# A change to a kernel

A Trainium2 kernel in raw Bass for eight cores. Each change is traced through the code before it is run; then its result is given, and at the end why.

## The inputs

The reference program's inputs, by name, type and shape, before any split over the cores:

~~~text
L0_attn_a_x: float32 [8, 2048, 1024]
L0_attn_a_Wq: float32 [1024, 1024]
L0_attn_a_Wk: float32 [1024, 1024]
L0_attn_a_Wv: float32 [1024, 1024]
L0_attn_b_norm1_w: float32 [1024]
L0_attn_b_Wq: float32 [1024, 1024]
L0_attn_b_Wk: float32 [1024, 1024]
L0_attn_b_Wv: float32 [1024, 1024]
L0_attn_b_beta_w: float32 [1024, 1]
L0_attn_b_beta_b: float32 [1]
L0_attn_b_Wo: float32 [1024, 1024]
L0_attn_b_alpha_logit: float32 [1024]
L0_attn_b_norm2_w: float32 [1024]
L0_attn_b_w_gate: float32 [1024, 2048]
L0_attn_b_w_up: float32 [1024, 2048]
L0_attn_b_w_down: float32 [2048, 1024]
L0_ffn_w_router: float32 [1024]
L0_ffn_W1: float32 [1024, 4096]
L0_ffn_b1: float32 [4096]
L0_ffn_W2: float32 [4096, 1024]
L0_ffn_b2: float32 [1024]
~~~

## The kernel

This version passes the check below. Parts that the changes do not touch are left out, as marked.

~~~python
import numpy as np
import ml_dtypes
from contextlib import ExitStack
import concourse.bass as bass
import concourse.mybir as mybir
from concourse.bass_utils import run_bass_kernel_spmd
F32 = mybir.dt.float32
BF16 = mybir.dt.bfloat16
I32 = mybir.dt.int32
AF = mybir.ActivationFunctionType
ALU = mybir.AluOpType
AX = mybir.AxisListType.X
BF = ml_dtypes.bfloat16
P = 128
B = 8
T = 2048
D = 1024
# ... lines 18 to 21 left out
NT = T // P
ND = D // P
# ... lines 24 to 31 left out
def build_consts():
    c = {}
    c['ident16'] = np.eye(P, dtype=np.float32).astype(BF)
# ... lines 35 to 37 left out
    ii = np.arange(P)[None, :]
# ... lines 39 to 57 left out
SIGNALS = [
# ... lines 59 to 76 left out
    [('a_ld6', 128), ('ab_vscan', 32)],
    [('ab_vcast', 32)],
    [('a_ld7', 128), ('ab_kmm', 32)],
    [('a_ownln', 16), ('ab_kev', 32)],
    [('a_owntr', 16), ('ab_dgmm', 4)],
    [('a_ownev', 16), ('ab_ssv', 1)],
    [('a_qmm', 16), ('ab_P0', 4)],
    [('a_qev', 16), ('ab_wos', 1)],
    [('a_stat', 32), ('ab_pmm', 64)],
    [('a_coef', 32), ('ab_pev', 64)],
    [('a_diag', 112), ('ab_invT', 4)],
    [('a_ymm', 64), ('ab_invTe', 4)],
    [('a_z', 16)],
    [('a_ysum', 16), ('ab_invA', 24)],
    [('a_ytr', 16), ('ab_invAe', 24)],
    [('a_yev', 16), ('ab_invC', 24)],
# ... lines 93 to 108 stand in the diff
    [('ab_wev1', 15)],
    [('ab_umm0', 16)],
    [('ab_umm1', 16)],
    [('ab_uev0', 16)],
    [('ab_uev1', 16)],
    [('ab_omm', 16)],
    [('ab_oev', 16)],
    [('ab_xl', 16)],
    [('ab_xt0', 16)],
    [('ab_xt1', 16)],
    [('ab_xt2', 16)],
    [('ab_xt3', 16)],
    [('ab_xt4', 16)],
    [('ab_xt5', 16)],
    [('ab_xt6', 16)],
    [('ab_xt7', 16)],
# ... lines 125 to 198 left out
class Mem:
# ... lines 200 to 202 left out
    def sb(self, name, shape, dtype):
        return self.es.enter_context(self.nc.sbuf_tensor(name, list(shape), dtype))
    def ps(self, name, shape, dtype=F32):
        return self.es.enter_context(self.nc.psum_tensor(name, list(shape), dtype))
# ... lines 207 to 227 left out
def emit(b, consts, cD, wD, x_all, out, sel_dram, upd_dram, y_dram):
# ... lines 229 to 237 left out
    def sem(name):
        return handles[name]
    def at(name, count):
        return bases[name] + count
# ... lines 242 to 247 left out
    cS = {}
    for nm, arr in consts.items():
        dt = BF16 if arr.dtype == BF else F32
        cS[nm] = b.sb('cs_' + nm, arr.shape, dt)
# ... lines 252 to 297 left out
        at_.update(onehot=at_['sdg'], rowv=at_['sdg'] + 4, prm=at_['sdg'] + 5)
    MOD_SHAPE.update(onehot=((P, NT * P), BF16), rowv=((P, 16 * NT), BF16), prm=((P, 18 * NT), F32))
# ... lines 300 to 322 left out
        ii = v.scalar_tensor_tensor(out=dot_scrs[inv][i % 2], in0=x_tok[:, tt * D:(tt + 1) * D], scalar=1.0, in1=r_bcs[inv][:, :],
                                    op0=ALU.mult, op1=ALU.mult, accum_out=m_dot[:, tt:tt + 1])
# ... lines 325 to 327 left out
    def emit_attn_a():
# ... lines 329 to 370 left out
        def attn_a_sync(s):
# ... lines 372 to 390 left out
            for side in range(2):
                tt = ND - 1 + side * (NT // 2)
                s.dma_start(out=x_last[:, side * D:(side + 1) * D], in_=x_all[0, tt * P:(tt + 1) * P, :]).then_inc(sem('a_xlast'), 16)
        @blk.gpsimd
        def attn_a_gpsimd(g):
# ... lines 396 to 422 left out
            def state_product(c, side):
                tt = c + side * (NT // 2)
                sc = s_fm[:, (c % 2) * T:(c % 2 + 1) * T]
                g.tensor_tensor(out=x_tok[:, tt * D:(tt + 1) * D], in0=x_tok[:, tt * D:(tt + 1) * D],
                                in1=sc[:, side::2], op=ALU.mult).then_inc(sem('a_prod'), 1)
            def add_x(i):
                c, side = divmod(i, 2)
                tt = c + side * (NT // 2)
                g.wait_ge(sem('a_prod'), at('a_prod', i + 1))
# ... lines 432 to 435 left out
            for c in range(ND - 1):
                g.wait_ge(sem('a_scan'), at('a_scan', 2 * c + 2))
                for side in range(2):
                    if c + side >= 2:
                        g.wait_ge(sem('a_dots'), at('a_dots', 2 * (c - 1) + side))
                    state_product(c, side)
                    add_x(2 * c + side)
# ... lines 443 to 448 left out
        def attn_a_scalar(s):
            def stats(gi):
                js = [j for j in range(4) if 4 * (gi % 2) + j not in DVE_STATS]
                s.drain()
                for q, j in enumerate(js):
# ... lines 454 to 456 left out
                    s.activation(out=scr_s[:, q * D:(q + 1) * D], in_=x_tile(n), func=AF.Identity, scale=1.0 / (32.0 * D),
                                 accum_out=mv[:, 2 * n:2 * n + 1])
                s.drain()
                for q, j in enumerate(js):
# ... lines 461 to 464 left out
            def own_norm(tt):
# ... lines 466 to 468 left out
                s.activation(out=onmr[:, tt:tt + 1], in_=nmean[:, tt:tt + 1], func=AF.Identity, scale=orst[:, tt:tt + 1])
# ... lines 470 to 472 left out
                s.activation(out=ownln[:, :], in_=x_tile(B * tt), func=AF.Identity, scale=orst[:, tt:tt + 1],
                             bias=onmr[:, tt:tt + 1]).then_inc(sem('a_ownln'), 1)
            def z_scale(tt):
# ... lines 476 to 479 left out
                s.activation(out=z_of(tt), in_=x_tile(n), func=AF.Identity, scale=coef[:, n:n + 1]).then_inc(sem('a_z'), 1)
            def q_evict(tt):
# ... lines 482 to 484 left out
                for h in range(2):
                    ii = s.activation(out=x_tok[:, tt * D + h * 512:tt * D + (h + 1) * 512],
                                      in_=qps[:, h * 512:(h + 1) * 512], func=AF.Identity)
                ii.then_inc(sem('a_qev'), 1)
            for k, dt in enumerate((2, 3, 6, 7)):
# ... lines 490 to 493 left out
                ii = s.activation(out=scr_s[:, k % 3 * D:(k % 3 + 1) * D], in_=wv32[:, dt * D:(dt + 1) * D], func=AF.Identity,
# ... lines 495 to 507 left out
            for i in (*range(NT - 3), NT - 2, NT - 3, NT - 1):
                c, side = divmod(i, 2)
                tt = c + side * (NT // 2)
# ... lines 511 to 516 left out
                s.activation(out=scr_s[:, 0:D], in_=x_tok[:, tt * D:(tt + 1) * D], func=AF.Identity, scale=1.0 / (32.0 * D),
                             accum_out=ag2[:, 2 * tt:2 * tt + 1])
                s.drain()
                s.activation(out=scr_s[:, D:2 * D], in_=x_tok[:, tt * D:(tt + 1) * D], func=AF.Square, scale=-1.0 / 32.0,
                             bias=ag2[:, 2 * tt:2 * tt + 1], accum_out=ag2[:, 2 * tt + 1:2 * tt + 2]).then_inc(sem('a_tstat'), 1)
        @blk.tensor
        def attn_a_tensor(t):
# ... lines 524 to 543 left out
            def own_transpose(tt):
# ... lines 545 to 547 left out
                for dt in range(ND):
                    ii = t.transpose(out=trq[:, dt * P:(dt + 1) * P], in_=ownln[:, dt * P:(dt + 1) * P],
                                     identity=cS['ident16'][:, :])
# ... lines 551 to 553 left out
                    t.wait_ge(sem('a_wq'), at('a_wq', 16))
# ... lines 555 to 564 left out
            def y_transpose(tt):
# ... lines 566 to 568 left out
                for dt in range(ND):
                    ii = t.transpose(out=try_[:, dt * P:(dt + 1) * P], in_=y16[:, dt * P:(dt + 1) * P],
                                     identity=cS['ident16'][:, :])
# ... lines 572 to 603 left out
        def attn_a_vector(v):
# ... lines 605 to 609 left out
            def tiles(gi):
                for j in range(4):
# ... lines 612 to 622 left out
                    elif j == 1:
# ... lines 624 to 697 left out
            def router_dot(i):
                c, side = divmod(i, 2)
                tt = c + side * (NT // 2)
                v.wait_ge(sem(f'a_xadd{i % 4}'), at(f'a_xadd{i % 4}', 16 * (i // 4 + 1)))
                return router_dot_tile(v, 0, tt, i)
            for c in range(ND):
                sc = s_fm[:, (c % 2) * T:(c % 2 + 1) * T]
                if c >= 2:
                    v.wait_ge(sem('a_prod'), at('a_prod', 2 * (c - 1)))
# ... lines 707 to 720 left out
            for side in range(2):
                tt = ND - 1 + side * (NT // 2)
                v.tensor_tensor(out=x_tok[:, tt * D:(tt + 1) * D], in0=x_tok[:, tt * D:(tt + 1) * D],
                                in1=s_fm[:, T + side:2 * T:2], op=ALU.mult)
                v.drain()
                v.tensor_tensor(out=x_tok[:, tt * D:(tt + 1) * D], in0=x_tok[:, tt * D:(tt + 1) * D],
                                in1=x_last[:, side * D:(side + 1) * D], op=ALU.add).then_inc(sem('a_xsum'), 1)
# ... lines 728 to 732 left out
    def xn_block(s, tb):
# ... lines 734 to 738 left out
        s.activation(out=rows.bitcast(F32)[:, :].rearrange('p (tt e) -> p tt e', tt=4)[:, :, 512], in_=m_score[:, 4 * tb:4 * tb + 4], func=AF.Identity)
        for tt in range(4 * tb, 4 * tb + 4):
            s.activation(out=rows[:, tt % 4 * SELW:tt % 4 * SELW + D], in_=x_tok[:, tt * D:(tt + 1) * D], func=AF.Identity,
# ... lines 742 to 767 left out
    NORM_GROUPS = [(0, 4), (4, 6), (6, 8), (8, 12), (12, 16)]
# ... lines 769 to 774 left out
    def norm_group_roots(v, g):
        lo, hi = NORM_GROUPS[g]
        n = hi - lo
        v.drain()
        for tt in range(lo, hi):
            v.bn_aggr(ag2[:, 2 * tt:2 * tt + 2], bn12[:, 12 * tt:12 * tt + 12])
        v.drain()
        var = ag2[:, 2 * lo + 1:2 * hi:2]
        v.tensor_scalar(out=ab_v8[:, 2 * lo:2 * lo + n], in0=var, scalar1=1e-05, scalar2=None, op0=ALU.add)
        v.tensor_scalar(out=ab_v8[:, 2 * lo + n:2 * hi], in0=var, scalar1=1.0 + 1e-06, scalar2=1e-11, op0=ALU.mult, op1=ALU.add)
        v.drain()
        v.reciprocal(out=ab_rec8[:, 2 * lo:2 * hi], in_=ab_v8[:, 2 * lo:2 * hi]).then_inc(sem('ab_rec'), 1)
    def norm_sqrt(s, g):
        lo, hi = NORM_GROUPS[g]
        s.wait_ge(sem('ab_rec'), at('ab_rec', g + 1))
        s.activation(out=ab_sq8[:, 2 * lo:2 * hi], in_=ab_rec8[:, 2 * lo:2 * hi], func=AF.Sqrt).then_inc(sem('ab_sq'), 1)
    def norm_scales(v, g):
        lo, hi = NORM_GROUPS[g]
        n = hi - lo
        v.wait_ge(sem('ab_sq'), at('ab_sq', g + 1))
        mean = ag2[:, 2 * lo:2 * hi:2]
        v.tensor_copy(asc[:, lo:hi], ab_sq8[:, 2 * lo + n:2 * hi])
        v.scalar_tensor_tensor(out=bsc[:, lo:hi], in0=mean, scalar=-1.0, in1=ab_sq8[:, 2 * lo + n:2 * hi],
                               op0=ALU.mult, op1=ALU.mult).then_inc(sem('ab_asc'), 1)
        v.tensor_copy(ab_s1[:, lo:hi], ab_sq8[:, 2 * lo:2 * lo + n])
        v.scalar_tensor_tensor(out=ab_nb[:, lo:hi], in0=mean, scalar=-1.0, in1=ab_sq8[:, 2 * lo:2 * lo + n],
# ... lines 801 to 804 left out
    def h_transpose(t, tt):
# ... lines 806 to 808 left out
        for dt in range(ND):
            ii = t.transpose(out=htr[tt % 2][:, dt * P:(dt + 1) * P], in_=m_rot[tt % 2][:, dt * P:(dt + 1) * P],
                             identity=cS['ident16'][:, :])
# ... lines 812 to 818 left out
    def emit_mod(inv):
        V = f'v{inv}_'
# ... lines 821 to 832 left out
        row_done = [48 + max(u for u, (rt, h) in enumerate(downs[3]) if rt == r) + 1 for r in range(8)]
# ... lines 834 to 930 left out
        def mod_vector(v):
            if inv == 0:
                v.wait_ge(sem('a_tstat'), at('a_tstat', NT))
# ... lines 934 to 965 left out
            def rank_late():
                for J in range(NT - 4, NT):
                    jl = J - (NT - 4)
                    v.tensor_scalar(out=cmp_late[:, jl * 12 * P:(jl + 1) * 12 * P], in0=rank_bc[:, 0:12 * P], scalar1=m_score[:, J:J + 1],
                                    scalar2=None, op0=ALU.is_ge, op1=ALU.add, accum_out=m_a1[:, J:J + 1]).then_inc(sem(V + 'cmp'), 1)
                v.wait_ge(sem(V + 'bc'), at(V + 'bc', 1))
                for J in range(NT - 4, NT):
                    jl = J - (NT - 4)
                    ii = v.scalar_tensor_tensor(out=cmp_[:, (4 * jl + jl) * P:(4 * jl + jl + 1) * P], in0=bc[:, J * P:(J + 1) * P],
                                                scalar=m_score[:, J:J + 1], in1=cS['mask_gt'][:, :], op0=ALU.is_ge, op1=ALU.mult,
                                                accum_out=m_a2[:, J:J + 1])
                    if jl > 0:
                        ii = v.tensor_scalar(out=cmp_[:, 4 * jl * P:(4 * jl + jl) * P], in0=bc[:, 12 * P:J * P], scalar1=m_score[:, J:J + 1],
# ... lines 979 to 1081 left out
        def mod_scalar(s):
# ... lines 1083 to 1092 left out
            for tt in range(NT if inv == 0 else 0):
                s.activation(out=xn[:, tt * SELW:tt * SELW + D], in_=x_tok[:, tt * D:(tt + 1) * D], func=AF.Identity,
                             scale=st['rstd'][:, tt:tt + 1], bias=st['nmr'][:, tt:tt + 1]).then_inc(sem(V + 'xn'), 1)
            for tt in range(NT):
                s.activation(out=x_tok[:, tt * D:(tt + 1) * D], in_=x_tok[:, tt * D:(tt + 1) * D], func=AF.Identity,
                             scale=st['rstd1'][:, tt:tt + 1], bias=st['nmr'][:, tt:tt + 1]).then_inc(sem(V + 'xln'), 1)
            s.wait_ge(sem('ld_fb1'), at('ld_fb1', 16))
            for q, u, ft, r0, w in ((q, u, *unit) for q in range(NQ4) for u, unit in enumerate(ups[q])):
# ... lines 1101 to 1109 left out
                if q == 1 and u >= 8:
                    rt = u - 8
                    s.wait_ge(sem(V + 'h2ev'), at(V + 'h2ev', 2 * rt + 2))
                    s.activation(out=acc[:, rt * D:(rt + 1) * D], in_=acc[:, rt * D:(rt + 1) * D], func=AF.Identity,
                                 scale=w_sel[:, rt:rt + 1]).then_inc(sem(V + 'scl'), 1)
        @blk.tensor
        def mod_tensor(t):
# ... lines 1117 to 1124 left out
            def late_sums():
# ... lines 1126 to 1133 left out
                for J in range(NT - 4, NT):
                    jl = J - (NT - 4)
                    t.wait_ge(sem(V + 'cmp'), at(V + 'cmp', J + 1))
                    for I in range(12):
                        t.matmul(rk[:, J * 16 + I:J * 16 + I + 1], lhsT=cmp_late[:, (jl * 12 + I) * P:(jl * 12 + I + 1) * P],
                                 rhs=cS['ones16'][:, :], start=True, stop=True)
                for J in range(NT - 4, NT):
                    jl = J - (NT - 4)
                    t.wait_ge(sem(V + 'cmp'), at(V + 'cmp', J + 5))
                    for I in range(jl + 1):
                        ii = t.matmul(rk[:, J * 16 + 12 + I:J * 16 + 13 + I], lhsT=cmp_[:, (4 * jl + I) * P:(4 * jl + I + 1) * P],
# ... lines 1145 to 1168 left out
            def sel_transpose(c):
# ... lines 1170 to 1172 left out
                for dt in range(ND):
                    ii = t.transpose(out=selps[c % 2][:, dt * P:(dt + 1) * P], in_=sel_tok[:, c * SELW + dt * P:c * SELW + (dt + 1) * P],
                                     identity=cS['ident16'][:, :])
# ... lines 1176 to 1230 left out
    es_mtr.enter_context(nc.psum_tensor('ab_mpad', [P, T], F32))
    mtr = [es_mtr.enter_context(nc.psum_tensor(f'ab_mtr{i}', [P, D], BF16)) for i in range(2)]
    es_mtr.close()
    def m_group_sums(v, lo, hi):
        v.drain()
        for tt in range(lo, hi):
            v.bn_aggr(ag2[:, 2 * tt:2 * tt + 2], bn12[:, 12 * tt:12 * tt + 12])
        v.drain()
        v.tensor_tensor(out=ab_ms[:, lo:hi], in0=ag2[:, 2 * lo:2 * hi:2], in1=ag2[:, 2 * lo:2 * hi:2], op=ALU.mult)
        v.drain()
        v.scalar_tensor_tensor(out=ab_ms[:, lo:hi], in0=ag2[:, 2 * lo + 1:2 * hi:2], scalar=1e-06, in1=ab_ms[:, lo:hi],
                               op0=ALU.add, op1=ALU.add)
        v.drain()
        v.reciprocal(out=ab_ms[:, lo:hi], in_=ab_ms[:, lo:hi]).then_inc(sem('ab_m_ms'), 1)
    def m_group_root(s, lo, hi):
        s.wait_ge(sem('ab_m_ms'), at('ab_m_ms', (8, 12, 14, 15, 16).index(hi) + 1))
        s.activation(out=ab_rstd[:, lo:hi], in_=ab_ms[:, lo:hi], func=AF.Sqrt).then_inc(sem('ab_m_rstd'), 1)
        s.drain()
    def m_normalize(s, tt):
        if tt >= 2:
            s.wait_ge(sem('ab_m_htr'), at('ab_m_htr', tt - 1))
        s.activation(out=m_rot[tt % 2][:, :], in_=x_tok[:, tt * D:(tt + 1) * D], func=AF.Identity,
                     scale=ab_rstd[:, tt:tt + 1]).then_inc(sem('ab_m_hem'), 1)
    def m_transpose(t, tt):
        t.wait_ge(sem('ab_m_hem'), at('ab_m_hem', tt + 1))
        if tt >= 2:
            t.wait_ge(sem('ab_m_hev'), at('ab_m_hev', tt - 1))
        for dt in range(ND):
            ii = t.transpose(out=mtr[tt % 2][:, dt * P:(dt + 1) * P], in_=m_rot[tt % 2][:, dt * P:(dt + 1) * P],
                             identity=cS['ident16'][:, :])
        ii.then_inc(sem('ab_m_htr'), 1)
    def m_evict(v, tt):
        v.wait_ge(sem('ab_m_htr'), at('ab_m_htr', tt + 1))
        sb, tl = divmod(tt, 4)
        v.tensor_tensor(out=xfm16[:, sb * 4096:(sb + 1) * 4096].rearrange('p (dt t) -> p dt t', dt=ND)[:, :, tl * P:(tl + 1) * P],
                        in0=mtr[tt % 2][:, :].rearrange('p (dt t) -> p dt t', dt=ND),
                        in1=n2w.unsqueeze(2).to_broadcast([P, ND, P]), op=ALU.mult).then_inc(sem('ab_m_hev'), 1)
    def emit_attnb():
# ... lines 1269 to 1274 stand in the diff
        gq3 = at_kib('gq3', (P, 15 * 512), BF16, 0)
        k_tok = at_kib('k_tok', (P, 8 * D), BF16, 34)
        s_st = at_kib('s_st', (P, ND * D), BF16, 50)
        k_fm = at_kib('k_fm', (P, ND * T), BF16, 66)
        v_scr = [at_kib('v_scr0', (P, 512), F32, 98), at_kib('v_scr1', (P, 512), F32, 132)]
        v_last = yag[:, 144:152]
        inv_mt = at_kib('inv_mt', (P, NT * P), BF16, 130)
        xt16 = x_tok.bitcast(BF16)
        bwo = xt16[:, 0:8192]
        bwq = xt16[:, 8192:16384]
        inv_pt = xt16[:, 14 * 2048:14 * 2048 + 512]
        inv_p = xt16[:, 15 * 2048:16 * 2048]
        ab_ssm = ab_ss[:, 16:32]
        es_ps = ExitStack()
        bank = [es_ps.enter_context(nc.psum_tensor(f'ab_bank{i}', [P, 512], F32)) for i in range(8)]
        es_ps.close()
        es_ps = ExitStack()
        bank0h = es_ps.enter_context(nc.psum_tensor('ab_bank0h', [P, 512], BF16))
        es_ps.close()
        dgram = bank[0:4]
        pj = bank[4:8]
        bankA, bankB, bankC = bank[1], bank[2], bank[3]
        bankG, bankQ = bank[4], bank[5]
        o_ps = bank[6:8]
        def w_ps(i, h):
            return bank[2 * (i % 2) + h]
        def fm_sb(buf, sb, dt, lo=0, hi=512):
            return buf[:, sb * 4096 + dt * 512 + lo:sb * 4096 + dt * 512 + hi]
# ... lines 1303 to 1309 stand in the diff
                return gq3[:, jl * 512:(jl + 1) * 512]
            base = (12 * 2048, 8 * 2048, 14 * 2048)[I]
            return xt16[:, base + jl * 512:base + (jl + 1) * 512]
        def qk_tile(I, j):
            jl = j - first_of(4 * I)
            if I == 3:
                return gq3[:, (7 + jl) * 512:(8 + jl) * 512]
            base = (13 * 2048, 10 * 2048, 14 * 2048 + 3 * 512)[I]
            return xt16[:, base + jl * 512:base + (jl + 1) * 512]
        def tiles_of(I):
            lst = []
            for j in range(first_of(4 * I), 4 * I + 4):
                if j < 4 * I + 3:
# ... lines 1323 to 1328 stand in the diff
                return []
# ... lines 1330 to 1342 stand in the diff
            return place[kind, I, j]
        M_TILES = {12: ((), (0, 1)), 13: ((2, 3), (4, 5)), 14: ((6, 7), (8, 9)), 15: ((10, 11), (12, 13))}
        M_GROUP = {7: (0, 8), 11: (8, 12), 13: (12, 14), 14: (14, 15), 15: (15, 16)}
        INV = [(g, kind, lev) for g in range(4) for kind, lev in [('T', 0)] + [x for lev in range(1, 7) for x in (('A', lev), ('C', lev))]]
        @blk.gpsimd
        def attn_b_gpsimd(g):
            g.wait_ge(sem(V + 'hem'), at(V + 'hem', 4))
            g.wait_ge(sem(V + 'xst0'), at(V + 'xst0', 16))
            g.dma_start(out=bwo.rearrange('p (k n) -> p k n', k=ND), in_=wD['bWo'].rearrange('(k p) n -> p k n', p=P)).then_inc(sem(V + 'wo_ld'), 16)
            g.wait_ge(sem(V + 'hem'), at(V + 'hem', 8))
            g.wait_ge(sem(V + 'xst1'), at(V + 'xst1', 16))
            g.dma_start(out=bwq.rearrange('p (k n) -> p k n', k=ND), in_=wD['bWq'].rearrange('(k p) n -> p k n', p=P)).then_inc(sem(V + 'wq_ld'), 16)
        @blk.sync
        def attn_b_sync(s):
            xv_ = x_tok[:, :].rearrange('p (tt d) -> p tt d', tt=NT)
            yv_ = y_dram.ap().rearrange('(tt p) d -> p tt d', p=P)
# ... lines 1359 to 1364 left out
            for i in range(NT):
                if i % 4 == 0:
                    if i < 8:
                        s.wait_ge(sem(V + 'pmm'), at(V + 'pmm', 32 * (i // 4 + 1)))
                    else:
                        s.wait_ge(sem(V + 'omm'), at(V + 'omm', i))
# ... lines 1371 to 1374 left out
        def attn_b_vector(v):
# ... lines 1376 to 1441 left out
            for g, kind, lev in INV:
                cols = slice(g * 512, (g + 1) * 512)
                k = 6 * g + lev
                if kind == 'T':
                    v.wait_ge(sem(V + 'invT'), at(V + 'invT', g + 1))
                    v.tensor_copy(inv_pt, bank0h[:, :])
                    v.tensor_tensor(out=inv_mt[:, cols].rearrange('p (q t) -> p q t', q=4), in0=bank0h[:, :].rearrange('p (q t) -> p q t', q=4),
                                    in1=cS['ident16'][:, :].unsqueeze(1).to_broadcast([P, 4, P]), op=ALU.add).then_inc(sem(V + 'invTe'), 1)
                elif kind == 'A':
# ... lines 1451 to 1461 left out
                        for q in range(4):
                            kk = 4 * g + q
                            ii = v.tensor_scalar(out=inv_mt[:, kk * P:(kk + 1) * P], in0=inv_mt[:, kk * P:(kk + 1) * P],
                                                 scalar1=ab_negc[:, kk:kk + 1], scalar2=None, op0=ALU.mult)
                        if g == 3:
                            ii.then_inc(sem(V + 'MT'), 1)
            def qk_evict(I, j):
                jj = max(0, j - 4 * I)
                n = tile_no('q', I, j)
                v.wait_ge(sem(V + 'tmm1'), at(V + 'tmm1', n + 1))
                dst = qk_tile(I, j)
                if j >= 4 * I:
                    ii = v.tensor_tensor(out=dst[:, jj * P:(jj + 1) * P], in0=bankQ[:, jj * P:(jj + 1) * P],
                                         in1=cS['mask_jle'][:, :], op=ALU.mult)
                    if jj < 3:
                        ii = v.tensor_copy(dst[:, (jj + 1) * P:512], bankQ[:, (jj + 1) * P:512])
# ... lines 1478 to 1485 stand in the diff
                v.wait_ge(sem(V + 'omm'), at(V + 'omm', i + 1))
                for h in range(2):
                    lo = i * D + h * 512
                    ii = v.tensor_tensor(out=x_tok[:, lo:lo + 512], in0=o_ps[h][:, :], in1=x_tok[:, lo:lo + 512], op=ALU.add)
                ii.then_inc(sem(V + 'oev'), 1)
            def x_stats(i):
                bn_tile_hook(v, i)
                if i in M_GROUP:
                    m_group_sums(v, *M_GROUP[i])
            for kind, I, j in tiles_of(0):
                if kind == 'q':
                    qk_evict(I, j)
            for i in range(NT):
                if i >= 1:
                    for h in range(2):
                        v.wait_ge(sem(V + f'wmm{h}'), at(V + f'wmm{h}', i))
                        uh = u_tok[:, i * D + h * 512:i * D + (h + 1) * 512]
                        v.tensor_tensor(out=uh, in0=w_ps(i, h)[:, :], in1=uh, op=ALU.add).then_inc(sem(V + f'wev{h}'), 1)
                lst = row_tiles(i)
                for tt in M_TILES.get(i, ((), ()))[0]:
                    m_evict(v, tt)
                for kind, I, j in lst[0:2]:
                    if kind == 'q':
                        qk_evict(I, j)
                v.wait_ge(sem(V + 'umm0'), at(V + 'umm0', i + 1))
                v.tensor_copy(u_tok[:, i * D:i * D + 512], w_ps(i, 0)[:, :]).then_inc(sem(V + 'uev0'), 1)
                if i >= 1:
                    o_add(i - 1)
                later = [(I, j) for kind, I, j in lst[2:] if kind == 'q']
                for I, j in later[:1]:
                    qk_evict(I, j)
                if i >= 1:
                    x_stats(i - 1)
# ... lines 1519 to 1526 stand in the diff
            x_stats(NT - 1)
        @blk.scalar
        def attn_b_scalar(s):
            def h_tile(tt):
                for g, (lo, hi) in enumerate(NORM_GROUPS):
                    if tt == lo:
                        s.wait_ge(sem(V + 'asc'), at(V + 'asc', g + 1))
                if tt >= 2:
                    s.wait_ge(sem(V + 'htr'), at(V + 'htr', tt - 1))
                s.activation(out=m_rot[tt % 2][:, :], in_=x_tok[:, tt * D:(tt + 1) * D], func=AF.Identity,
                             scale=asc[:, tt:tt + 1], bias=bsc[:, tt:tt + 1]).then_inc(sem(V + 'hem'), 1)
            def k_evict(n):
                sb, c = divmod(n, ND)
                s.wait_ge(sem(V + 'kmm'), at(V + 'kmm', n + 1))
                s.activation(out=fm_sb(k_fm, sb, c), in_=pj[n % 4][:, :], func=AF.Identity).then_inc(sem(V + 'kev'), 1)
            def v_cast(n):
                g, c = divmod(n, ND)
                s.wait_ge(sem(V + 'vscan'), at(V + 'vscan', n + 1))
                s.activation(out=v_fm[:, c * T + g * 512:c * T + (g + 1) * 512], in_=v_scr[n % 2][:, :],
                             func=AF.Identity).then_inc(sem(V + 'vcast'), 1)
# ... lines 1547 to 1550 left out
            s.activation(out=btw16, in_=btw, func=AF.Identity).then_inc(sem(V + 'btw'), 1)
# ... lines 1552 to 1566 left out
            s.wait_ge(sem(V + 'ssv'), at(V + 'ssv', 1))
            s.activation(out=ab_kn, in_=ab_ssm, func=AF.Sqrt)
            s.drain()
            for n in range(64):
                s.wait_ge(sem(V + 'pmm'), at(V + 'pmm', n + 1))
                if n < 32:
                    tt, h = divmod(n, 2)
                    ii = s.activation(out=u_tok[:, tt * D + h * 512:tt * D + (h + 1) * 512], in_=pj[n % 4][:, :], func=AF.Identity,
                                      scale=ab_kn[:, tt:tt + 1])
                else:
                    sb, c = divmod(n - 32, ND)
                    ii = s.activation(out=fm_sb(q_fm, sb, c), in_=pj[n % 4][:, :], func=AF.Identity)
                ii.then_inc(sem(V + 'pev'), 1)
            def g_evict(I, j):
                lo = (max(-1, j - 4 * I) + 1) * P
                n = tile_no('g', I, j)
                s.wait_ge(sem(V + 'tmm0'), at(V + 'tmm0', n + 1))
# ... lines 1584 to 1592 stand in the diff
                    g_evict(I, j)
            for i in range(NT):
                lst = row_tiles(i)
                if i - 2 in M_GROUP:
                    m_group_root(s, *M_GROUP[i - 2])
                for tt in M_TILES.get(i, ((), ()))[1]:
                    m_normalize(s, tt)
                for kind, I, j in lst[0:2]:
                    if kind == 'k':
                        k_tok_evict(I, j)
                    if kind == 'g':
                        g_evict(I, j)
                s.wait_ge(sem(V + 'umm1'), at(V + 'umm1', i + 1))
                s.activation(out=u_tok[:, i * D + 512:(i + 1) * D], in_=w_ps(i, 1)[:, :], func=AF.Identity).then_inc(sem(V + 'uev1'), 1)
                s.wait_ge(sem(V + f'xrl{i % 4}'), at(V + f'xrl{i % 4}', 16 * (i // 4 + 1)))
                s.activation(out=x_tok[:, i * D:(i + 1) * D], in_=x_tok[:, i * D:(i + 1) * D], func=AF.Identity, scale=ab_s1[:, i:i + 1],
                             bias=ab_nb[:, i:i + 1]).then_inc(sem(V + 'xl'), 1)
                for kind, I, j in lst[2:]:
                    if kind == 'k':
# ... lines 1612 to 1619 stand in the diff
        def attn_b_tensor(t):
            def k_unit(n):
                sb, c = divmod(n, ND)
                if c >= 4:
                    t.wait_ge(sem(V + 'kev'), at(V + 'kev', n - 3))
                elif sb >= 1:
                    t.wait_ge(sem(V + 'vscan'), at(V + 'vscan', n - 3))
                for dt in range(ND):
                    ii = t.matmul(pj[n % 4][:, :], lhsT=bwk[:, dt * D + c * P:dt * D + (c + 1) * P], rhs=fm_sb(h_fm, sb, dt),
                                  start=dt == 0, stop=dt == ND - 1)
                ii.then_inc(sem(V + 'kmm'), 1)
            def v_unit(n):
                sb, c = divmod(n, ND)
                if c >= 4:
                    t.wait_ge(sem(V + 'vscan'), at(V + 'vscan', n - 3))
                else:
                    t.wait_ge(sem(V + 'kev'), at(V + 'kev', ND * sb + c + 5))
# ... lines 1637 to 1691 left out
            def inv_piece(g, kind, lev):
# ... lines 1693 to 1695 left out
                if kind == 'T':
                    t.wait_ge(sem(V + 'P0'), at(V + 'P0', g + 1))
                    for q in range(4):
                        ii = t.transpose(out=bank0h[:, pt4[q]], in_=inv_p[:, blk4[q]], identity=cS['ident16'][:, :])
                    ii.then_inc(sem(V + 'invT'), 1)
                elif kind == 'A':
# ... lines 1702 to 1721 left out
                    inv_piece(*INV[n - 4])
            t.wait_ge(sem(V + 'pev'), at(V + 'pev', 64))
            def kq_tile(kind, I, j):
                n = tile_no(kind, I, j)
                jj = max(-1, j - 4 * I)
                which = 0 if kind == 'g' else 1
                lo = (jj + 1) * P if kind == 'g' else max(0, jj) * P
                if n >= 1:
                    t.wait_ge(sem(V + f'tev{which}'), at(V + f'tev{which}', n))
                src = k_fm if kind == 'g' else q_fm
                dst = bankG if kind == 'g' else bankQ
                for dt in range(ND):
                    ii = t.matmul(dst[:, lo:512], lhsT=fm_tile(k_fm, j, dt), rhs=fm_sb(src, I, dt, lo), start=dt == 0, stop=dt == ND - 1)
                ii.then_inc(sem(V + f'tmm{which}'), 1)
            def k_turn(I, j):
                t.wait_ge(sem(V + 'tev0'), at(V + 'tev0', tile_no('k', I, j)))
# ... lines 1738 to 1759 stand in the diff
                I, il = divmod(i, 4)
                for h in range(2):
# ... lines 1762 to 1774 stand in the diff
                                 rhs=u_tok[:, j * D + h * 512:j * D + (h + 1) * 512], start=j == 0, stop=False)
            def w_last(i):
                I, il = divmod(i, 4)
                for h in range(2):
                    t.wait_ge(sem(V + f'uev{h}'), at(V + f'uev{h}', i))
                    j = i - 1
                    t.matmul(w_ps(i, h)[:, :], lhsT=g_tile(I, j)[:, il * P:(il + 1) * P],
                             rhs=u_tok[:, j * D + h * 512:j * D + (h + 1) * 512], start=j == 0, stop=True).then_inc(sem(V + f'wmm{h}'), 1)
            def u_solve(i):
                for h in range(2):
                    if i >= 1:
                        t.wait_ge(sem(V + f'wev{h}'), at(V + f'wev{h}', i))
                    t.matmul(w_ps(i, h)[:, :], lhsT=inv_mt[:, i * P:(i + 1) * P], rhs=u_tok[:, i * D + h * 512:i * D + (h + 1) * 512],
                             start=True, stop=True).then_inc(sem(V + f'umm{h}'), 1)
            def o_row(i):
                I, il = divmod(i, 4)
                if i >= 1:
                    t.wait_ge(sem(V + 'oev'), at(V + 'oev', i))
                t.wait_ge(sem(V + 'tev1'), at(V + 'tev1', tile_no('q', I, 4 * I + 3) + 1))
                for h in range(2):
                    t.wait_ge(sem(V + f'uev{h}'), at(V + f'uev{h}', i + 1))
                    if i >= SROWS:
                        for c in range(ND):
                            t.matmul(o_ps[h][:, :], lhsT=fm_tile(q_fm, i, c), rhs=s_st[:, c * D + h * 512:c * D + (h + 1) * 512],
                                     start=c == 0, stop=False)
                    for j in range(first_of(i), i + 1):
                        ii = t.matmul(o_ps[h][:, :], lhsT=qk_tile(I, j)[:, il * P:(il + 1) * P],
                                      rhs=u_tok[:, j * D + h * 512:j * D + (h + 1) * 512], start=j == 0, stop=j == i)
                ii.then_inc(sem(V + 'omm'), 1)
            for x in tiles_of(0):
# ... lines 1805 to 1818 stand in the diff
                    t.wait_ge(sem(V + 'tev0'), at(V + 'tev0', total(V + 'tev0')))
                    t.wait_ge(sem(V + 'tev1'), at(V + 'tev1', total(V + 'tev1')))
                for tt in M_TILES.get(i, ((), ()))[1]:
                    m_transpose(t, tt)
                if i + 1 < NT:
                    I1 = (i + 1) // 4
                    if i + 1 < 4 or (i + 1) % 4:
                        t.wait_ge(sem(V + 'tev0'), at(V + 'tev0', tile_no('g', I1, 4 * I1 + 2) + 1))
                        w_first(i + 1)
# ... lines 1828 to 1834 stand in the diff
            o_row(NT - 1)
    gate_t = xb16[:, 0:4096]
    prod_t = xb16[:, 4096:8192]
    def emit_mlp():
        V = 'ab_'
        NTB = NT // 4
        psA, psR = stage_psum('mlp')
        @blk.vector
        def mlp_vector(v):
            for tt in range(14, NT):
                m_evict(v, tt)
            def tile_stats(tt):
                v.drain()
                v.bn_stats(bn12[:, 12 * tt:12 * tt + 6], x_tok[:, tt * D:tt * D + 512])
                v.bn_stats(bn12[:, 12 * tt + 6:12 * tt + 12], x_tok[:, tt * D + 512:(tt + 1) * D])
                router_dot_tile(v, 1, tt, tt)
# ... lines 1851 to 1854 left out
            def block_scores(tb):
                lo, hi = 4 * tb, 4 * tb + 4
                v.drain()
                v.tensor_scalar(out=m_rec[:, lo:hi], in0=ag2[:, 2 * lo + 1:2 * hi:2], scalar1=1e-05, scalar2=None, op0=ALU.add)
                v.drain()
                v.reciprocal(out=m_rec[:, lo:hi], in_=m_rec[:, lo:hi]).then_inc(sem(V + 'm_rec'), 1)
                v.wait_ge(sem(V + 'm_root'), at(V + 'm_root', tb + 1))
                v.tensor_tensor(out=m_score[:, lo:hi], in0=m_dot[:, lo:hi], in1=st['rstd'][:, lo:hi], op=ALU.mult)
                v.scalar_tensor_tensor(out=st['nmr'][:, lo:hi], in0=ag2[:, 2 * lo:2 * hi:2], scalar=-1.0, in1=st['rstd'][:, lo:hi], op0=ALU.mult, op1=ALU.mult)
                v.tensor_scalar(out=st['rstd1'][:, lo:hi], in0=st['rstd'][:, lo:hi], scalar1=1.0, scalar2=None, op0=ALU.add).then_inc(sem('v1_nmr'), 1)
                v.drain()
                v.tensor_tensor(out=rank_bc[:, 12 * P:T].rearrange('p (q t) -> p q t', q=4),
                                in0=cS['ident32'][:, :].unsqueeze(1).to_broadcast([P, 4, P]),
                                in1=m_score[:, lo:hi].unsqueeze(2).to_broadcast([P, 4, P]), op=ALU.mult).then_inc(sem(V + 'm_sdiag'), 1)
# ... lines 1869 to 1880 left out
            for fh in range(2):
                for tb in range(NTB):
# ... lines 1883 to 1892 left out
                    for ttl in range(4):
# ... lines 1894 to 1907 left out
                        elif fh == 1:
# ... lines 1909 to 1915 left out
        def mlp_scalar(s):
            m_group_root(s, 14, 15)
            m_normalize(s, 14)
            for fh in range(2):
                for tb in range(NTB):
                    gidx = fh * NTB + tb
                    for ft in range(ND):
# ... lines 1923 to 1930 left out
                        if fh == 1 and tb >= 1 and ft == 6:
                            s.wait_ge(sem(V + 'm_bc'), at(V + 'm_bc', tb))
                            s.activation(out=rank_bc[:, (tb - 1) * 512:tb * 512], in_=psA[3][:, 0:512], func=AF.Identity).then_inc(sem(V + 'm_bcrow'), 1)
# ... lines 1934 to 1936 left out
            for tt in range(NT - 4, NT - 1):
# ... lines 1938 to 1940 left out
                s.activation(out=gate_t[:, 3 * D:4 * D], in_=xt, func=AF.Identity, scale=1.0 / (32.0 * D), accum_out=mean)
# ... lines 1942 to 1944 left out
                s.activation(out=mean, in_=mean, func=AF.Identity, scale=32.0).then_inc(sem(V + 'm_lst'), 1)
        @blk.tensor
        def mlp_tensor(t):
            for fh in range(2):
                t.wait_ge(sem(V + f'wg{fh}'), at(V + f'wg{fh}', 16))
                for tb in range(NTB):
# ... lines 1951 to 1981 left out
                    for ttl in range(4):
                        di = 4 * gidx + ttl
                        if di >= 2:
                            t.wait_ge(sem(V + 'm_xadd'), at(V + 'm_xadd', 2 * (di - 1)))
                        for nh in range(2):
                            dst = psA[4 + ttl % 2][:, 0:512] if nh == 0 else psR[:, ttl % 2 * 512:ttl % 2 * 512 + 512]
                            for ff in range(ND):
                                if ttl == 0 and nh == 0:
                                    t.wait_ge(sem(V + 'm_pev'), at(V + 'm_pev', gidx * ND + ff + 1))
                                ii = t.matmul(dst, lhsT=prod_t[:, ff * 512 + ttl * P:ff * 512 + (ttl + 1) * P], rhs=wd_buf[:, ff * D + nh * 512:ff * D + (nh + 1) * 512], start=ff == 0, stop=ff == ND - 1)
                            ii.then_inc(sem(V + 'm_dmm'), 1)
        @blk.gpsimd
        def mlp_gpsimd(g):
            def load_gate(fh):
                g.dma_start(out=wg_buf[:, :].rearrange('p (k n) -> p k n', k=ND), in_=wD['b_gate'].rearrange('(k p) n -> p k n', p=P)[:, :, fh * D:(fh + 1) * D]).then_inc(sem(V + f'wg{fh}'), 16)
            def load_up(fh):
# ... lines 1998 to 2004 stand in the diff
            g.drain()
            g.wait_ge(sem(V + 'omm'), at(V + 'omm', NT))
            g.dma_start(out=r_bcs[1][:, :], in_=wD['f_router'][0, :].partition_broadcast(P)).then_inc(sem('v1_ldr'), 16)
            load_down(0)
            g.wait_ge(sem(V + 'm_ms'), at(V + 'm_ms', 5))
            g.tensor_tensor(out=ab_rstd[:, NT - 1:NT], in0=ab_ms[:, NT - 1:NT], in1=half1[:, 0:1], op=ALU.pow).then_inc(sem(V + 'm_pow'), 1)
            g.dma_start(out=mod_buf[1]['w1'][:, :].rearrange('p (k n) -> p k n', k=ND),
                        in_=wD['fW1'].rearrange('(k p) n -> p k n', p=P)[:, :, 0:D]).then_inc(sem('v1_ldw1'), 16)
            fill_rows(g, 1)
            for tt in range(NT):
                if tt == NT - 4:
                    g.wait_ge(sem(V + 'm_gmm'), at(V + 'm_gmm', 8 * NTB))
                    load_gate(1)
                    g.wait_ge(sem(V + 'm_umm'), at(V + 'm_umm', 8 * NTB))
                    load_up(1)
                if tt == NT - 1:
# ... lines 2021 to 2054 left out
~~~

## The check

Each version is built for the chip and then run in the instruction-level simulator with its race detector on. The run must end, and the outputs must be finite and agree with the reference within bounds. A version can fail by a data race, a semaphore race, a deadlock, NaN or inf, wrong values, a read of memory that it has not written, or a refusal by the build. The simulator fills memory that was never written with NaN and refuses most reads of bytes that still belong to an earlier tile. The race detector takes semaphore waits and drains, with what follows from them, as order. Queue order serves between TensorE's matmuls and transposes, except in the row-tile case below; on another engine it does not order a compute instruction's write after an earlier compute instruction's read, whatever the distance. It also counts as data races, when nothing orders them, two engines on one PSUM bank and 32-partition quadrant, reads included; two matmuls from different row tiles of one tiling mode into one bank and quadrant; and two Pool instructions in which different Q7 cores both read or both write the same 16 partitions, the cores being counted from each operand's start partition. A wait on an engine's compute instruction covers its earlier compute instructions. Most reads of SBUF or PSUM bytes last written under another tensor's name are refused, padding included.

## Change 1, to the kernel above

~~~diff
--- before.py
+++ after.py
@@ -93,16 +93,16 @@
     [('a_mmm', 16), ('ab_invCe', 24)],
     [('a_scan', 16), ('ab_MT', 1)],
     [('a_dots', 12)],
-    [('a_prod', 14), ('ab_tmm0', 36)],
+    [('a_prod', 14), ('ab_tmm0', 44)],
     [('a_xadd0', 64), ('ab_wk_ld', 16), ('ab_wd0', 16)],
     [('a_xadd1', 64), ('ab_wo_ld', 16), ('ab_wg1', 16)],
     [('a_xadd2', 48), ('ab_wq_ld', 16), ('ab_wu1', 16)],
     [('a_xadd3', 48)],
     [('a_xlast', 32)],
     [('a_xsum', 2)],
-    [('a_tstat', 16), ('ab_tev0', 36)],
-    [('ab_tmm1', 32)],
-    [('ab_tev1', 32)],
+    [('a_tstat', 16), ('ab_tev0', 44)],
+    [('ab_tmm1', 36)],
+    [('ab_tev1', 36)],
     [('ab_wmm0', 15)],
     [('ab_wmm1', 15)],
     [('ab_wev0', 15)],
@@ -1269,6 +1269,7 @@
         V = 'ab_'
         NSB = 4
         SROWS = NT // 2
+        BLOCKS = (0, SROWS, SROWS + 4)
         v_fm = at_kib('v_fm', (P, ND * T), BF16, 0)
         q_fm = at_kib('q_fm', (P, ND * T), BF16, 0)
         u_tok = at_kib('u_tok', (P, NT * D), BF16, 98)
@@ -1303,7 +1304,7 @@
         def fm_tile(buf, tt, dt):
             return fm_sb(buf, tt // 4, dt, tt % 4 * P, (tt % 4 + 1) * P)
         def first_of(i):
-            return i // SROWS * SROWS
+            return max(lo for lo in BLOCKS if lo <= i)
         def g_tile(I, j):
             jl = j - first_of(4 * I)
             if I == 3:
@@ -1323,6 +1324,8 @@
                     lst.append(('g', I, j))
                 lst.append(('q', I, j))
             return lst
+        def state_of(lo):
+            return 's' if lo == SROWS else 't'
         def row_tiles(i):
             I, il = divmod(i, 4)
             if I + 1 >= NSB:
@@ -1330,13 +1333,13 @@
             lst = tiles_of(I + 1)
             n = len(lst)
             lst = lst[il * n // 4:(il + 1) * n // 4]
-            if i < SROWS:
-                lst = lst + [('k', I, i)]
-            if i == SROWS - 1:
-                lst = [lst[0], lst[2], lst[1]] + [('s', h, c) for h in range(2) for c in range(ND)]
+            lst = lst + [('k', I, i)]
+            if i + 1 in BLOCKS:
+                kind = state_of(i + 1)
+                lst = [lst[0], lst[2], lst[1]] + [(kind, h, c) for h in range(2) for c in range(ND)]
             return lst
         def side_of(kind, I, j):
-            return {'g': 0, 'k': 0, 'q': 1, 's': j % 2}[kind]
+            return {'g': 0, 'k': 0, 'q': 1, 's': j % 2, 't': j % 2}[kind]
         order = tiles_of(0) + [x for i in range(NT) for x in row_tiles(i)]
         place = {x: sum(side_of(*y) == side_of(*x) for y in order[:n]) for n, x in enumerate(order)}
         def tile_no(kind, I, j):
@@ -1478,8 +1481,8 @@
                 else:
                     ii = v.tensor_copy(dst[:, :], bankQ[:, :])
                 ii.then_inc(sem(V + 'tev1'), 1)
-            def s_evict(h, c):
-                v.wait_ge(sem(V + 'tmm1'), at(V + 'tmm1', tile_no('s', h, c) + 1))
+            def s_evict(kind, h, c):
+                v.wait_ge(sem(V + 'tmm1'), at(V + 'tmm1', tile_no(kind, h, c) + 1))
                 v.tensor_copy(s_st[:, c * D + h * 512:c * D + (h + 1) * 512], bankQ[:, :]).then_inc(sem(V + 'tev1'), 1)
             def o_add(i):
                 v.wait_ge(sem(V + 'xl'), at(V + 'xl', i + 1))
@@ -1519,8 +1522,8 @@
                 for I, j in later[1:]:
                     qk_evict(I, j)
                 for kind, h, c in lst[2:]:
-                    if kind == 's' and c % 2 == 1:
-                        s_evict(h, c)
+                    if kind in ('s', 't') and c % 2 == 1:
+                        s_evict(kind, h, c)
                 for tt in M_TILES.get(i, ((), ()))[1]:
                     m_evict(v, tt)
             o_add(NT - 1)
@@ -1584,9 +1587,10 @@
                 s.activation(out=g_tile(I, j)[:, lo:512], in_=bankG[:, lo:512], func=AF.Identity).then_inc(sem(V + 'tev0'), 1)
             def k_tok_evict(I, j):
                 s.wait_ge(sem(V + 'tmm0'), at(V + 'tmm0', tile_no('k', I, j) + 1))
-                s.activation(out=k_tok[:, j * D:(j + 1) * D], in_=mtr[0][:, :], func=AF.Identity).then_inc(sem(V + 'tev0'), 1)
-            def s_evict(h, c):
-                s.wait_ge(sem(V + 'tmm0'), at(V + 'tmm0', tile_no('s', h, c) + 1))
+                jl = j - first_of(j)
+                s.activation(out=k_tok[:, jl * D:(jl + 1) * D], in_=mtr[0][:, :], func=AF.Identity).then_inc(sem(V + 'tev0'), 1)
+            def s_evict(kind, h, c):
+                s.wait_ge(sem(V + 'tmm0'), at(V + 'tmm0', tile_no(kind, h, c) + 1))
                 s.activation(out=s_st[:, c * D + h * 512:c * D + (h + 1) * 512], in_=bankG[:, :], func=AF.Identity).then_inc(sem(V + 'tev0'), 1)
             for kind, I, j in tiles_of(0):
                 if kind == 'g':
@@ -1612,8 +1616,8 @@
                         k_tok_evict(I, j)
                     if kind == 'g':
                         g_evict(I, j)
-                    if kind == 's' and j % 2 == 0:
-                        s_evict(I, j)
+                    if kind in ('s', 't') and j % 2 == 0:
+                        s_evict(kind, I, j)
                 for tt in M_TILES.get(i + 1, ((), ()))[0]:
                     m_normalize(s, tt)
         @blk.tensor
@@ -1738,22 +1742,27 @@
                 for dt in range(ND):
                     ii = t.transpose(out=mtr[0][:, dt * P:(dt + 1) * P], in_=fm_tile(k_fm, j, dt), identity=cS['ident16'][:, :])
                 ii.then_inc(sem(V + 'tmm0'), 1)
-            def s_tile(h, c):
-                side = side_of('s', h, c)
-                t.wait_ge(sem(V + f'tev{side}'), at(V + f'tev{side}', tile_no('s', h, c)))
+            def s_tile(kind, h, c):
+                side = side_of(kind, h, c)
+                hi = SROWS if kind == 's' else SROWS + 4
+                lo = first_of(hi - 1)
+                t.wait_ge(sem(V + f'tev{side}'), at(V + f'tev{side}', tile_no(kind, h, c)))
                 if c == 0:
-                    t.wait_ge(sem(V + f'uev{h}'), at(V + f'uev{h}', SROWS))
+                    t.wait_ge(sem(V + f'uev{h}'), at(V + f'uev{h}', hi))
                 if h == 0 and c == 0:
-                    t.wait_ge(sem(V + 'tev0'), at(V + 'tev0', tile_no('k', 1, SROWS - 1) + 1))
-                for j in range(SROWS):
-                    ii = t.matmul((bankG, bankQ)[side][:, :], lhsT=k_tok[:, j * D + c * P:j * D + (c + 1) * P],
-                                  rhs=u_tok[:, j * D + h * 512:j * D + (h + 1) * 512], start=j == 0, stop=j == SROWS - 1)
+                    t.wait_ge(sem(V + 'tev0'), at(V + 'tev0', tile_no('k', (hi - 1) // 4, hi - 1) + 1))
+                dst = (bankG, bankQ)[side]
+                if kind == 't':
+                    t.matmul(dst[:, :], lhsT=cS['ident16'][:, :], rhs=s_st[:, c * D + h * 512:c * D + (h + 1) * 512], start=True, stop=False)
+                for j in range(lo, hi):
+                    ii = t.matmul(dst[:, :], lhsT=k_tok[:, (j - lo) * D + c * P:(j - lo) * D + (c + 1) * P],
+                                  rhs=u_tok[:, j * D + h * 512:j * D + (h + 1) * 512], start=j == 0, stop=j == hi - 1)
                 ii.then_inc(sem(V + f'tmm{side}'), 1)
             def side_tile(kind, I, j):
                 if kind == 'k':
                     k_turn(I, j)
-                elif kind == 's':
-                    s_tile(I, j)
+                elif kind in ('s', 't'):
+                    s_tile(kind, I, j)
                 else:
                     kq_tile(kind, I, j)
             def w_first(i):
@@ -1762,13 +1771,13 @@
                     if i >= 2:
                         t.wait_ge(sem(V + f'uev{h}'), at(V + f'uev{h}', i - 1))
                     if i >= SROWS:
-                        if i == SROWS and h == 0:
+                        if i in BLOCKS and h == 0:
                             for side in range(2):
-                                t.wait_ge(sem(V + f'tev{side}'), at(V + f'tev{side}', tile_no('s', 1, ND - 2 + side) + 1))
+                                t.wait_ge(sem(V + f'tev{side}'), at(V + f'tev{side}', tile_no(state_of(i), 1, ND - 2 + side) + 1))
                         for c in range(ND):
                             ii = t.matmul(w_ps(i, h)[:, :], lhsT=fm_tile(k_fm, i, c), rhs=s_st[:, c * D + h * 512:c * D + (h + 1) * 512],
-                                          start=c == 0, stop=i == SROWS and c == ND - 1)
-                    if i == SROWS:
+                                          start=c == 0, stop=i in BLOCKS and c == ND - 1)
+                    if i >= SROWS and i in BLOCKS:
                         ii.then_inc(sem(V + f'wmm{h}'), 1)
                     for j in range(first_of(i), i - 1):
                         t.matmul(w_ps(i, h)[:, :], lhsT=g_tile(I, j)[:, il * P:(il + 1) * P],
@@ -1805,14 +1814,14 @@
                 kq_tile(*x)
             t.wait_ge(sem(V + 'MT'), at(V + 'MT', 1))
             for i in range(NT):
-                if i % SROWS:
+                if i not in BLOCKS:
                     w_last(i)
                 lst = row_tiles(i)
                 for x in lst[0:2]:
                     side_tile(*x)
                 for tt in M_TILES.get(i, ((), ()))[0]:
                     m_transpose(t, tt)
-                if i >= 1:
+                if i >= 1 and i != SROWS + 4:
                     o_row(i - 1)
                 u_solve(i)
                 if i == 12:
@@ -1828,7 +1837,9 @@
                         for x in lst[2:]:
                             side_tile(*x)
                     else:
-                        for x in lst[2:]:
+                        for n, x in enumerate(lst[2:]):
+                            if i == SROWS + 3 and n == 1:
+                                o_row(i)
                             side_tile(*x)
                         t.wait_ge(sem(V + 'tev0'), at(V + 'tev0', tile_no('g', I1, 4 * I1 + 2) + 1))
                         w_first(i + 1)
@@ -1998,7 +2009,7 @@
                 g.dma_start(out=wu_buf[:, :].rearrange('p (k n) -> p k n', k=ND), in_=wD['b_up'].rearrange('(k p) n -> p k n', p=P)[:, :, fh * D:(fh + 1) * D]).then_inc(sem(V + f'wu{fh}'), 16)
             def load_down(fh):
                 g.dma_start(out=wd_buf[:, :].rearrange('p (k n) -> p k n', k=ND), in_=wD['b_down'].rearrange('(k p) n -> p k n', p=P)[:, fh * ND:(fh + 1) * ND, :]).then_inc(sem(V + f'wd{fh}'), 16)
-            g.wait_ge(sem(V + 'omm'), at(V + 'omm', NT // 2))
+            g.wait_ge(sem(V + 'omm'), at(V + 'omm', NT - 3))
             load_gate(0)
             load_up(0)
             g.memset(half1[:, :], 0.5)
~~~

### Trace

1. The hunks in order.
- SIGNALS: `ab_tmm0` and `ab_tev0` go from 36 to 44; `ab_tmm1` and `ab_tev1` from 32 to 36.
- `BLOCKS = (0, 8, 12)` is new, and `first_of` returns the largest block start not above i.
- `state_of` is new; `row_tiles` adds a `'k'` for every row up to 11 and 16 `'t'` tiles at i=11; `side_of` learns `'t'`.
- Both `s_evict` functions take a kind; their loops accept `'t'`.
- `k_tok_evict` indexes `k_tok` by `j - first_of(j)`.
- `s_tile` takes a kind; `'t'` first puts `s_st` through `ident16`.
- `w_first` treats row 12 as it treated row 8; `w_last(12)` disappears.
- `o_row(11)` moves from i=12 to i=11, between `q` 15 and the first `t`.
- The Pool engine's first gate load waits on `omm` 13 instead of 8.

2. Do the signal totals match? Tiles of I=0: j 0..3, 3 g and 4 q. I=1: j 0..7, 7 g and 8 q. I=2: j 8..11, 3 g and 4 q. I=3 now starts at `first_of(12)` = 12: 3 g and 4 q. That gives 16 g and 20 q. There are 12 k, since `row_tiles` returns `[]` from i=12. The s and t tiles give 8 per side each. Side 0: 16+12+8+8 = 44. Side 1: 20+8+8 = 36. Both totals agree. For `wmm`: `w_last` runs for 1-7, 9-11 and 13-15, which is 13, and `w_first` adds rows 8 and 12, giving 15 as declared.

3. `row_tiles` by hand. `tiles_of(3)` is g12 q12 g13 q13 g14 q14 q15, n=7. i=8: [g12, k8]. i=9: [q12, g13, k9]. i=10: [q13, g14, k10]. i=11: slice 5:7 gives [q14, q15, k11], reordered to [q14, k11, q15] plus 16 t. i=7 gives [q10, k7, q11] plus 16 s. The tensor queue, the scalar queue (g, k, even c) and the vector queue (q, odd c) visit each side in this order, so every `tile_no` count is reached by the matching increment. At i=9, k9 is in `lst[2:]` on both tensor and scalar.

4. Could `k_tok` be rewritten while still being read? `k_tok_evict(8)` writes slot 0, which the s tiles read at i=7. The scalar engine waits for `tmm0` of k8, whose transposes follow the s matmuls in the tensor queue. The Trainium skill's tensor page says matmuls start and complete in program order, and a wait covers earlier instructions. Slots 0..3 then hold rows 8..11. `s_tile('t', 0, 0)` waits `tev0` to `tile_no('k', 2, 11) + 1`; the tuple was made with I = 11//4 = 2, so the key exists. The t matmuls read `(j - lo)` with lo = `first_of(11)` = 8, slots 0..3. This agrees with the writer.

5. The t accumulation. `dst` is `bankG` or `bankQ`, all 512 columns. The identity matmul has `start=True, stop=False`; then j=8..11 have `start=j == 0`, false, and stop at j=11. The seed enters through the tensor engine with a first-matmul flag, which the Trainium skill's PSUM page names as the sound way to seed a nonzero value. `ident16` and `s_st` are bf16, with 128 by 128 stationary and 512 moving columns: legal, one bank. The result is the old state plus the sum over rows 8..11.

6. Does a t eviction destroy state that is still needed? `s_st[:, c*D + h*512 ...]` is read by its own t tile, by `w_first` of rows 8..11 and by `o_row` 8..11. At i=11 the tensor queue issues `w_last(11)`, q14, k11, `o_row(10)`, `u_solve(11)`, q15, `o_row(11)`, then t(0,0). Each eviction waits on its t tile's `tmm`, after all those readers. Each t tile touches only its own slice, so another tile's eviction does not meet it. The old write of s_st was already waited for by `w_first(8)` on both sides. Even c belongs to scalar in both passes and odd c to vector, so writers do not cross.

7. Does the moved `o_row(11)` block? It needs `oev` 11, given by vector's `o_add(10)` at i=11, after `umm0` 12; `uev0` and `uev1` 12, given at i=11 before any t eviction; and `tev1` past q(2,11), long done. Vector at i=11 runs q14, `uev0`, `o_add(10)`, q15, `x_stats(10)`, then odd t. Scalar runs k11, `uev1`, `xl`, then even t. None of these wants a t tile before `o_row(11)`. At i=12 `o_add(11)` waits `omm` 12, already produced; the i=12 copy is skipped, so `omm` stays at 16 in all.

8. Row 12. `w_first(12)` waits both `tev` counts through t(1,6) and t(1,7), the last of each side. It waits `uev` 11, so row 10 has left banks 0 and 1. It stops at c=7 and increments `wmm`. With `w_last(12)` gone, its `uev` 12 wait goes too, but no row-11 u operand remains in row 12's product; t already waited for `uev` 12. `u_solve(12)` waits `wev` 12. Row 13: c products unstopped, range(12, 12) empty, then `w_last(13)` adds j=12 and stops. `o_row(12)` adds j=12 to the state product. Rows 8..11 reach row 12 only through the state, once.

9. PSUM sharing: after the 8 KiB pad `mtr[0]` lies in bank 4, `bankG`'s bank, and `mtr[1]` in bank 5. t(0,0) waits for k11's eviction, t(0,1) for q15's. At i=12 the waits for `total(tev0)` = 44 and `total(tev1)` = 36 precede `m_transpose`. Reads follow full writes under their own name, and k tiles use `mtr[0]` on both sides.

10. Storage with other lifetimes. The I=3 tiles use `gq3` slots 0..2 and 7..10, inside its 15 slots; the first lands at i=8, when only q_fm sb 2 and 3 are still read. The x_tok reload of rows 12..15 waits `omm` 12, that is `o_row(11)`, the last reader of the I=2 tiles; correct at its earlier place too.

11. The Pool load. If `wg_buf` or `wu_buf` lies on `k_tok`, `omm` 8 would no longer suffice, because rows 8..11 are now written there. `omm` 12 precedes t; `omm` 13 is `o_row(12)`, emitted at i=13 after all t tiles. The wait on 13 therefore covers the last `k_tok` reads. Whether anything else of rows 13..15 shares those buffers rests on left-out addresses; the wait only became later, and the live regions for those rows only shrank. No cycle arises, since `o_row(12)` does not need Pool.

12. Numbers: the state is rounded to bf16 a second time, a rounding of the sort already made in `s_st`, so a bound failure is unlikely. The riskiest new access is the t eviction over `s_st`, closed by `o_row(11)` being placed before the t tiles and by the `tmm` wait. The forecast is a pass, with residual doubt in the unprinted addresses.

Verdict before the run: it passes the check (chance of passing: 88 in 100).

### Result

The version passed the check. It also gave the right result on a Trainium2 chip.

## Why change 1 passed

A near version failed with a data race:

~~~text
RaceCondition: Single-core race (core 0)
WRITE(wg_buf_45) without proper synchronization with prior op WRITE(k_tok_5681) which is Activation instruction #639, but this WRITE is only synchronized with Activation instructions through #638. The current op is SDMA packets on SWDGE queue 0 (qPoolDynamic) engines 0,1,2,3,4,5,6,7,8,9,10,11,12,13,14,15 (#75 on engine 0).
Prior Instruction I-7030 : ACT Activation out=[dt.bfloat16@k_tok_5681_set:[[8192, 128], [1, 1024]]] in=[dt.bfloat16@ab_mtr0_set:[[1024, 128], [1, 1024]], 0, 1, 0] func=ActivationFunctionType.Identity  update:S[a_tstat]++1
[cut]
~~~

From that version to this one:

~~~diff
--- before.py
+++ after.py
@@ -2010,5 +2010,5 @@
             def load_down(fh):
                 g.dma_start(out=wd_buf[:, :].rearrange('p (k n) -> p k n', k=ND), in_=wD['b_down'].rearrange('(k p) n -> p k n', p=P)[:, fh * ND:(fh + 1) * ND, :]).then_inc(sem(V + f'wd{fh}'), 16)
-            g.wait_ge(sem(V + 'omm'), at(V + 'omm', NT // 2))
+            g.wait_ge(sem(V + 'omm'), at(V + 'omm', NT - 3))
             load_gate(0)
             load_up(0)
~~~

The easiest place to break is the reuse of `k_tok` beside the weight load for the next stage. Before the change `k_tok_evict` stopped after row 7; now `lst = lst + [('k', I, i)]` runs for rows 8 to 11 too, so the scalar engine writes `k_tok` until row 11 and the `t` tiles read it after that. The Pool queue's `load_gate(0)` writes `wg_buf`, and the message shows that it meets `k_tok` in memory.

With the old wait `at(V + 'omm', NT // 2)`, the load needs only `o_row(7)`. The near version's message names exactly this pair: the DMA write of `wg_buf` against an Activation write of `k_tok` from `ab_mtr0`, which is `k_tok_evict`; the only differing line is that wait.

`NT - 3` is 13, so the load waits for `o_row(12)`. The tensor queue issues that at i=13, after every `t` matmul at i=11. Those matmuls follow `t.wait_ge(sem(V + 'tev0'), ... tile_no('k', (hi - 1) // 4, hi - 1) + 1)`, so the scalar writes through row 11 come before them. The Trainium skill's tensor page says matmuls start and complete in program order, so the `omm` count covers both the writes and the reads of `k_tok`.

The trace in hindsight. The forecast was right. Step 11 decided it: it asked whether the gate load shares bytes with `k_tok` and showed that `omm` 13 follows the last `t` read. Its "If `wg_buf` or `wu_buf` lies on `k_tok`" rested on left-out addresses; the near version's message settles it for `wg_buf`.

Step 6 holds: `w_first(8)` to `w_first(11)` and `o_row(8)` to `o_row(11)` read the old state, and all stand before the first `t` tile in the tensor queue. Recounted, step 2 gives 44, 36 and 15, as declared. Step 12's doubt about the second bf16 rounding is settled by the passing run and by the right result on the chip.

To carry over. When a change lets a buffer be written for more rows, find each later load that reuses its bytes under another name and recount whether the semaphore value it waits for now follows the last new write and read.
